# Three-layer graph network with edge messages, normalisation and a final graph convolution

A Trainium2 kernel in raw Bass, and a series of changes to it. Each change is traced through the code, then its result is given.

The kernel treats 50000 nodes as 98 groups (49 pairs, parity `k`) and 12500 edges as 98 tiles, cut into 14 chunks of 7 tiles (7 chunk pairs), over three layers and a final pass with `l` equal to `LAYERS`. The gpsimd engine gathers destination and source rows into `got[k]` through the index tiles `get_ix[k]`, writes destination rows to `HD` and scatters results, while the vector, tensor and scalar engines form messages, sum them per destination and apply the dense layers. After the layers, `group_steps` runs a software pipeline in which a stage of lead d works in step s on group s + d, where group 2i + k is pair i of parity k. The buffers `fs[k]`, `fo[k]` and `fx2[k]` of that pipeline are views of storage that the edge passes use as `sel[k]`, `ea[k]` and `msg[k]`. Only semaphores order the engines: a DMA adds 16 when it completes and a compute instruction adds 1, save one in `edge_stats` that adds 2 to `mix_up[k]`.

## The inputs

The reference program's inputs, by name, type and shape:

~~~text
x: float32 [50000, 128]
src: int32 [12500]
dst: int32 [12500]
edge_attr_128: float32 [12500, 128]
L0_gnn_eps: float32 [3]
L0_gnn_W1: float32 [3, 128, 256]
L0_gnn_b1: float32 [3, 256]
L0_gnn_gamma: float32 [3, 256]
L0_gnn_beta: float32 [3, 256]
L0_gnn_W2: float32 [3, 256, 128]
L0_gnn_b2: float32 [3, 128]
L0_gnn_lin_w: float32 [512, 128]
L0_gnn_lin_b: float32 [128]
L1_gnn_W: float32 [128, 128]
~~~

## The kernel

This version passes the check below. Parts that the changes do not touch are left out, as marked.

~~~python
from contextlib import ExitStack
import concourse.bass as bass
from concourse import mybir
F32 = mybir.dt.float32
I32 = mybir.dt.int32
BF16 = mybir.dt.bfloat16
ALU = mybir.AluOpType
ACT = mybir.ActivationFunctionType
P = 128
D = 128
NODES = 50000
EDGES = 12500
LAYERS = 3
R = 4
GROUP = P * R
GROUPS = -(-NODES // GROUP)
PAIRS = GROUPS // 2
ROWS = GROUPS * GROUP
TAIL_P = (NODES - (GROUPS - 1) * GROUP) // R
TILES = -(-EDGES // P)
TAIL_E = EDGES - (TILES - 1) * P
CT = 7
CPAIRS = TILES // CT // 2
FAR = 1 << 20
INV_N = 1.0 / NODES
EPS = 1e-5
HALVES = ((0, 4), (4, 7))
BATCH_DMAS = 6
XS = GROUPS // (2 * CPAIRS)
X_LAG = 4
BN_STEPS = 14
def steps(eng, end, peeled=1):
    yield from range(peeled)
    with eng.Fori(peeled, end) as i:
        yield i
def group_steps(eng, stages):
    def step(i, k):
        for do, lead in stages:
            t = k + lead
            if not isinstance(i, int) or 0 <= 2 * i + t < GROUPS:
                do(i + t // 2, t % 2)
    head, tail = 3, PAIRS - 1
    step(-1, 1)
    for s in range(2 * head):
        step(s // 2, s % 2)
    with eng.Fori(head, tail) as i:
        step(i, 0)
        step(i, 1)
    for s in range(2 * tail, 2 * tail + 6):
        step(s // 2, s % 2)
def gnn_kernel(nc, x, src, dst, edge_attr, eps, W1, b1, gamma, beta, W2, b2, lin_w, lin_b, Wc, out):
    ds = bass.ds
    H = [None] + [nc.dram_tensor(f"h{l}_rows", [GROUPS, P, R * D], F32).ap() for l in range(1, LAYERS + 1)]
    Z = nc.dram_tensor("z_rows", [GROUPS, P, R * D], F32).ap()
    HD = nc.dram_tensor("h_at_dst", [2 * CPAIRS, P, CT * D], F32).ap()
    GR = nc.dram_tensor("g_rows", [GROUPS, P, R * D], F32).ap()
    LAST = nc.dram_tensor("last_rows_dram", [1, TILES, D], F32).ap()
# ... lines 58 to 60 left out
    BODY = (GROUPS - 1) * GROUP
# ... lines 62 to 66 left out
    with ExitStack() as ctx:
        def sb(name, shape, dt=F32):
            return ctx.enter_context(nc.sbuf_tensor(name, shape, dt))
        def sem(name):
            return ctx.enter_context(nc.semaphore(name))
        def sems(name, n=2):
            return [sem(f"{name}{k}") for k in range(n)]
        def bufs(name, shape, dt=F32):
            return [sb(f"{name}{k}", shape, dt) for k in range(2)]
# ... lines 76 to 116 left out
        A = sb("A", [P, TILES, D])
# ... lines 118 to 149 left out
        psZ = ctx.enter_context(nc.psum_tensor("psZ", [P, 512], F32))
        psU = ctx.enter_context(nc.psum_tensor("psU", [P, 4, 512], F32))
        psH = [ctx.enter_context(nc.psum_tensor(f"psH{k}", [P, 512], F32)) for k in range(2)]
        psG = ctx.enter_context(nc.psum_tensor("psG", [P, 512], F32))
# ... lines 154 to 165 left out
        cross_add = sem("cross_add"); got_used = sems("got_used")
        cross_T = sem("cross_T"); zz_up = sem("zz_up"); zzw = sem("zzw"); zw_up = sem("zw_up"); bn_sums = sem("bn_sums")
        bn_var_up = sem("bn_var_up"); bn_std_up = sem("bn_std_up"); bn_up = sem("bn_up")
        rows_in = sems("rows_in"); z_T = sems("z_T"); zT_up = sems("zT_up")
        u_up = sems("u_up"); v_up = sems("v_up"); h_sum = sems("h_sum"); h_bias = sems("h_bias"); h_up = sems("h_up")
        gram_up = sems("gram_up"); gram_add = sem("gram_add"); stored = sems("stored")
        f_in = sems("f_in"); f_T = sems("f_T"); f_copied = sems("f_copied"); f_lin = sems("f_lin"); f_y = sems("f_y")
        f_stat = sem("f_stat"); f_rec = sem("f_rec"); f_var = sem("f_var"); f_std = sem("f_std"); f_norm = sem("f_norm"); f_norm2 = sem("f_norm2"); f_std2 = sem("f_std2"); f_rec2 = sem("f_rec2"); f_stat2 = sem("f_stat2"); f_var2 = sem("f_var2"); f_x2 = sems("f_x2")
        f_x2T = sems("f_x2T"); f_x2c = sems("f_x2c"); f_w = sems("f_w"); f_g = sems("f_g"); f_s = sems("f_s"); f_o = sems("f_o")
        f_stored = sems("f_stored"); e_out = sem("e_out"); e_stat = sem("e_stat"); e_var = sem("e_var"); e_std = sem("e_std"); e_rec = sem("e_rec"); e_nm = sem("e_nm"); bn_step = sem("bn_step"); out_done = sems("out_done")
        def plain(eng):
            eng.sem_inc(passed, 1)
        block = ctx.enter_context(nc.Block())
        @block.sync
        def _(sp):
            sp.wait_ge(ids_pad, 1)
            whole = (TILES - 1) * P
            for slot, ids in ((0, dst), (2, src)):
                sp.dma_start(id_rows[0:TILES - 1, slot, :], ids[0:whole].rearrange("(t p) -> t p", p=P)).then_inc(ids_in, 16)
# ... lines 185 to 194 left out
            def store_x(c, q):
                sp.wait_ge(x_scaled, c * XS + q + 1)
                sp.dma_start(Z[ds(c * XS + q, 1), :, :].rearrange("o p (r d) -> (o p) r d", r=R), xg[q][:, :, 0:D]).then_inc(z_built[q], 16)
            def pass_x(c, first=False, tail=False):
                for q in range(XS):
                    if q >= X_LAG:
# ... lines 201 to 208 left out
                    if tail and q == XS - 1:
                        sp.dma_start(xg[q][0:TAIL_P, :, 0:D], x_tail).then_inc(x_in[q], 16)
                    else:
                        sp.dma_start(xg[q][:, :, 0:D], x_groups[ds(c * XS + q, 1), :, :, :].rearrange("o p r d -> (o p) r d")).then_inc(x_in[q], 16)
            def load_hd(l, j, k):
                sp.wait_ge(hd_stored[k], 16 * (l * CPAIRS + j + 1))
                plain(sp)
                sp.wait_ge(mix_up[k], 2 * (l * CPAIRS + j))
                sp.wait_ge(msg_up[k], min(l + 1, LAYERS) * CPAIRS)
                sp.dma_start(ea[k][:, :, :], HD[ds(2 * j + k, 1), :, :].rearrange("o p (t d) -> (o p) t d", d=D)).then_inc(hd_in[k], 16)
            def load_ea(l, j, k, last=False):
                sp.wait_ge(msg_up[k], l * CPAIRS + j)
                sp.wait_ge(mix_up[k], 2 * l * CPAIRS)
                c = (2 * j + k) * CT
                if last:
                    sp.dma_start(ea[k][:, 0:CT - 1, :], ea_tiles[:, c:c + CT - 1, :]).then_inc(ea_in[k], 16)
                    sp.dma_start(ea[k][0:TAIL_E, CT - 1, :], edge_attr[(TILES - 1) * P:EDGES, :]).then_inc(ea_tail_in, 16)
                else:
                    sp.dma_start(ea[k][:, :, :], ea_tiles[:, ds(c, CT), :]).then_inc(ea_in[k], 16)
            def load_last_rows(l):
                for k in range(2):
                    sp.wait_ge(a_up[k], 2 * CPAIRS * (l + 1))
                sp.dma_start(LAST, A[P - 1:P, :, :]).then_inc(last_out, 16)
                sp.wait_ge(last_out, 16 * (l + 1))
                sp.dma_start(last_rows[:, :], LAST.rearrange("o t d -> (o t) d")).then_inc(last_in, 16)
            def h_group(y, g, to, done, tail=False):
                if y:
                    sp.dma_start(to, H[y][ds(g, 1), :, :].rearrange("o p (r d) -> (o p) r d", r=R)).then_inc(done, 16)
                elif tail:
                    sp.dma_start(to[0:TAIL_P], x_tail).then_inc(done, 16)
                else:
                    sp.dma_start(to, x_groups[ds(g, 1), :, :, :].rearrange("o p r d -> (o p) r d")).then_inc(done, 16)
            def load_rows(l, n, i):
                for k in range(2):
                    need = sp.value_load(put_need[0:1, k, ds(i, 1)], min_val=16 * CT, max_val=16 * CT * CPAIRS)
                    sp.wait_ge(put_done[k], need + 16 * CT * CPAIRS * l)
                    plain(sp)
                for k in range(2):
                    sp.wait_ge(z_T[k], n)
                    plain(sp)
                    sp.dma_start(z[k][:, :], Z[ds(2 * i + k, 1), :, :].rearrange("o p n -> (o p) n")).then_inc(rows_in[k], 16)
            def store_pair(l, i):
                n = l * PAIRS + i
                for k in range(2):
                    sp.wait_ge(h_up[k], n + 1)
                    sp.dma_start(H[l + 1][ds(2 * i + k, 1), :, :].rearrange("o p (r d) -> (o p) r d", r=R),
                                 hp[k][:, :, :]).then_inc(stored[k], 16)
                    if l < LAYERS - 1:
                        sp.wait_ge(z_new_up[k], n + 1)
                        sp.dma_start(Z[ds(2 * i + k, 1), :, :].rearrange("o p (r d) -> (o p) r d", r=R),
                                     z_new[k][:, :, 0:D]).then_inc(z_stored[k], 16)
# ... lines 260 to 302 left out
            for k in range(2):
                sp.wait_ge(stored[k], 16 * PAIRS * LAYERS)
            def load_f(i, k, last=False):
                if not isinstance(i, int) or i:
                    for half in range(2):
                        sp.wait_ge(f_T[half], 4 * i + 2 * k - 2)
                for y in range(LAYERS + 1):
                    h_group(y, 2 * i + k, fh[k][y], f_in[k], last)
            def store_gs(i, k):
                sp.wait_ge(f_g[k], i + 1)
                sp.dma_start(GR[ds(2 * i + k, 1), :, :].rearrange("o p (r d) -> (o p) r d", r=R), fg[k][:, :, :]).then_inc(f_stored[k], 16)
                sp.wait_ge(f_s[k], i + 1)
                sp.dma_start(Z[ds(2 * i + k, 1), :, :].rearrange("o p (r d) -> (o p) r d", r=R), fs[k]).then_inc(f_stored[k], 16)
            def store_out(i, k, tail=False):
                sp.wait_ge(f_o[k], i + 1)
                if tail:
                    sp.dma_start(out_tail.rearrange("p (r d) -> p r d", r=R), fo[k][0:TAIL_P]).then_inc(f_stored[k], 16)
                else:
                    sp.dma_start(out_groups[ds(2 * i + k, 1), :, :].rearrange("o p (r d) -> (o p) r d", r=R), fo[k]).then_inc(f_stored[k], 16)
            ahead = 7
            for g in range(ahead):
                load_f(g // 2, g % 2)
            for i in steps(sp, (GROUPS - 1 - ahead) // 2):
                for k in range(2):
                    store_gs(i, k)
                    load_f(i + (k + ahead) // 2, (k + ahead) % 2)
                    store_out(i, k)
            for g in range((GROUPS - 1 - ahead) // 2 * 2, GROUPS):
                store_gs(g // 2, g % 2)
                if g + ahead < GROUPS:
                    load_f((g + ahead) // 2, (g + ahead) % 2, last=g + ahead == GROUPS - 1)
                store_out(g // 2, g % 2, tail=g == GROUPS - 1)
            load_last_rows(LAYERS)
            for k in range(2):
                sp.wait_ge(f_stored[k], 48 * PAIRS)
            for j in steps(sp, CPAIRS):
                for k in range(2):
                    load_hd(LAYERS, j, k)
            for k in range(2):
                sp.wait_ge(out_done[k], 16 * CT * CPAIRS)
        @block.gpsimd
        def _(pool):
            taken = [0]
            def after(ins):
                taken[0] += 1
                ins.then_inc(consts, 1)
                pool.wait_ge(consts, taken[0])
            after(pool.memset(id_rows[:, 0, :], FAR))
            after(pool.memset(id_rows[:, 1, :], -1))
# ... lines 352 to 371 left out
            def stage(table, ix, c, done, n):
                pool.tensor_copy(ix[:, :], table[:, ds(c * CT, CT)]).then_inc(done, 1)
                pool.wait_ge(done, n)
                plain(pool)
            def gather(rows, to, ix, done):
                for t in range(CT):
                    pool.indirect_dma_start(to[:, t, :], None, rows, bass.IndirectOffsetOnAxis(ix[:, t:t + 1], 0),
                                            bounds_check=rows.shape[0] - 1, oob_is_err=False).then_inc(done, 16)
            def scatter(rows, ix, target, done):
                for t in range(CT):
                    pool.indirect_dma_start(target, bass.IndirectOffsetOnAxis(ix[:, t:t + 1], 0), rows[:, t, :], None,
                                            bounds_check=NODES - 1, oob_is_err=False).then_inc(done, 16)
            def gather_src(l, j, k, rows):
                if l < LAYERS:
                    pool.wait_ge(hd_stored[k], 16 * CPAIRS * (l + 1))
                    pool.wait_ge(got_used[k], l * CPAIRS + j)
                else:
                    pool.wait_ge(tile_sum[k], l * CPAIRS + j)
                c = 2 * j + k
                stage(src_i, get_ix[k], c, staged_src, l * 2 * CPAIRS + c + 1)
                gather(rows, got[k], get_ix[k], src_in[k])
            def gather_dst(l, j, k, rows):
                c = 2 * j + k
                if l:
                    need = pool.value_load(reach[0:1, ds(c, 1)], min_val=16, max_val=16 * PAIRS)
                    for kk in range(2):
                        if l < LAYERS:
                            pool.wait_ge(z_stored[kk], need + 16 * PAIRS * (l - 1))
                        else:
                            pool.wait_ge(f_stored[kk], need * 3)
                    pool.wait_ge(got_used[k], l * CPAIRS)
                pool.wait_ge(hd_stored[k], 16 * (l * CPAIRS + j))
                plain(pool)
                stage(dst_i, get_ix[k], c, staged_dst, l * 2 * CPAIRS + c + 1)
                gather(rows, got[k], get_ix[k], dst_in[k])
            def store_hd(l, j, k):
                pool.wait_ge(dst_in[k], 16 * CT * (l * CPAIRS + j + 1))
                plain(pool)
                pool.dma_start(HD[ds(2 * j + k, 1), :, :].rearrange("o p (t d) -> (o p) t d", d=D), got[k][:, :, :]).then_inc(hd_stored[k], 16)
            def gather_all_dst(l, rows):
                gather_dst(l, 0, 0, rows)
                gather_dst(l, 0, 1, rows)
                store_hd(l, 0, 0)
                with pool.Fori(1, CPAIRS) as j:
                    gather_dst(l, j, 0, rows)
                    store_hd(l, j - 1, 1)
                    gather_dst(l, j, 1, rows)
                    store_hd(l, j, 0)
            def gather_all_src(l, rows):
                gather_src(l, 0, 0, rows)
                store_hd(l, CPAIRS - 1, 1)
                gather_src(l, 0, 1, rows)
                with pool.Fori(1, CPAIRS) as j:
                    gather_src(l, j, 0, rows)
                    gather_src(l, j, 1, rows)
            def put_rows(l, j, k):
                c = 2 * j + k
                n = l * 2 * CPAIRS + c + 1
                pool.wait_ge(put_done[k], 16 * CT * (l * CPAIRS + j))
                pool.wait_ge(z_rows, n)
                plain(pool)
                pool.tensor_copy(msg[k][:, :, :], A[:, ds(c * CT, CT), :]).then_inc(put_copied, 1)
                stage(put_i, put_ix[k], c, staged_put, n)
                pool.wait_ge(put_copied, n)
                plain(pool)
                scatter(msg[k], put_ix[k], Z_flat, put_done[k])
            pool.wait_ge(dst_ix, 1)
            gather_all_dst(0, x)
            pool.wait_ge(src_ix, 1)
            for l in range(LAYERS):
                for k in range(2):
                    if l:
                        pool.wait_ge(stored[k], 16 * PAIRS * l)
                        pool.wait_ge(z_stored[k], 16 * PAIRS * l)
                gather_all_src(l, H_flat[l])
                if l == 0:
                    for q in range(XS):
                        pool.wait_ge(z_built[q], 16 * 2 * CPAIRS)
                for j in steps(pool, CPAIRS):
                    for k in range(2):
                        put_rows(l, j, k)
                gather_all_dst(l + 1, Z_flat)
            for k in range(2):
                pool.wait_ge(f_stored[k], 48 * PAIRS)
            gather_all_src(LAYERS, GR_flat)
            for j in steps(pool, CPAIRS):
                for k in range(2):
                    c = 2 * j + k
                    pool.wait_ge(out_done[k], 16 * CT * j)
                    plain(pool)
                    stage(put_i, put_ix[k], c, staged_put, LAYERS * 2 * CPAIRS + c + 1)
                    pool.wait_ge(e_out, c + 1)
                    plain(pool)
                    scatter(msg[k], put_ix[k], out, out_done[k])
        @block.vector
        def _(dve):
            taken = [0]
            def after(ins):
                ins.then_inc(dve_step, 1)
                taken[0] += 1
                dve.wait_ge(dve_step, taken[0])
            dve.wait_ge(ids_in, 96)
            for slot, row in ((0, 0), (2, 3)):
# ... lines 475 to 493 left out
            def add_gram(n):
                dve.wait_ge(gram_up[1], n + 1)
                dve.wait_ge(gram_add, n)
                dve.tensor_tensor(gram[:, :], gram[:, :], psG[:, 0:D + 1], ALU.add).then_inc(gram_add, 1)
            dve.wait_ge(ident_up, 1)
            def scale_x(c):
                for q in range(XS):
                    dve.wait_ge(x_in[q], 16 * (c + 1))
                    dve.tensor_scalar(xg[q][:, :, 0:D], xg[q][:, :, 0:D], self_w[:, 0:1], None, ALU.mult).then_inc(x_scaled, 1)
                dve.wait_ge(x_used, (c + 1) * XS)
                dve.wait_ge(x_add, c)
                dve.tensor_tensor(gram[:, :], gram[:, :], psG[:, 0:D + 1], ALU.add).then_inc(x_add, 1)
            def make_msg(l, j, k, last=False):
                n = l * CPAIRS + j
                dve.wait_ge(src_in[k], 16 * CT * (n + 1))
                dve.wait_ge(ea_in[k], 16 * (n + 1))
                if last:
                    dve.wait_ge(ea_tail_in, 16 * (l + 1))
                dve.wait_ge(tile_sum[k], n)
                dve.tensor_tensor(msg[k][:, :, :], got[k][:, :, :], ea[k][:, :, :], ALU.add).then_inc(got_used[k], 1)
                dve.wait_ge(got_used[k], l * CPAIRS + j + 1)
                dve.tensor_scalar(msg[k][:, :, :], msg[k][:, :, :], 0.0, None, ALU.max).then_inc(msg_up[k], 1)
            def make_total(l, j, k):
                dve.wait_ge(carry_sum[k], l * CPAIRS + j + 1)
                for b, (lo, hi) in enumerate(HALVES):
                    ins = dve.tensor_tensor(tot[k][:, lo:hi, :], A[:, ds((2 * j + k) * CT + lo, hi - lo), :],
                                            psU[:, 2 * k + b, 0:(hi - lo) * D].rearrange("p (t d) -> p t d", d=D), ALU.add)
                return ins
            def make_mix(l, j, k):
# ... lines 523 to 525 left out
                if l == 0:
                    dve.tensor_scalar(ea[k][:, :, :], ea[k][:, :, :], self_w[:, 0:1], None, ALU.mult).then_inc(hd_scaled, 1)
                    dve.wait_ge(hd_scaled, c + 1)
                dve.wait_ge(tot_up[k], n + 1)
                dve.scalar_tensor_tensor(mix[k][:, :, 0:D], tot[k][:, :, :], 0.5, ea[k][:, :, :], ALU.mult, ALU.add).then_inc(mixed, 1)
                dve.tensor_tensor(A[:, ds(c * CT, CT), :], tot[k][:, :, :], ea[k][:, :, :], ALU.add).then_inc(z_rows, 1)
                dve.wait_ge(z_rows, l * 2 * CPAIRS + c + 1)
                dve.wait_ge(mixed, l * 2 * CPAIRS + c + 1)
                rep = rep_c[:, ds(c * CT, CT)]
                dve.tensor_tensor(mix[k][:, :, 0:D], mix[k][:, :, 0:D], rep.unsqueeze(2).to_broadcast([P, CT, D]), ALU.mult).then_inc(mix_up[k], 1)
                dve.tensor_copy(mix[k][:, :, D:D + 1], rep.unsqueeze(2)).then_inc(mix_up[k], 1)
            def add_cross(l, j, k):
                n = l * CPAIRS + j
                dve.wait_ge(cross_sum[k], n + 1)
                dve.wait_ge(cross_add, 2 * n + k)
                dve.tensor_tensor(cross[:, :], cross[:, :], psH[k][:, 0:D + 1], ALU.add).then_inc(cross_add, 1)
            def finish_pair(l, n):
                for k in range(2):
                    dve.wait_ge(h_sum[k], n + 1)
                    dve.wait_ge(h_up[k], n)
                    dve.tensor_tensor(hsum[k][:, :, :], psH[k][:, :].rearrange("p (r d) -> p r d", d=D),
                                      b2_bc[:, :, :].to_broadcast([P, R, D]), ALU.add).then_inc(h_bias[k], 1)
                    if l < LAYERS - 1:
                        dve.wait_ge(h_bias[k], n + 1)
                        dve.wait_ge(gram_up[k], n)
                        dve.wait_ge(z_stored[k], 16 * n)
                        dve.tensor_scalar(z_new[k][:, :, 0:D], hsum[k][:, :, :], 0.0, self_w[:, l + 1:l + 2], ALU.max, ALU.mult).then_inc(z_new_up[k], 1)
            dve.wait_ge(w_up, 16)
            after(dve.tensor_scalar(self_w[:, :], eps_in[:, :], 1.0, None, ALU.add))
            def mask_sel(c):
                part = sel_all[:, ds(c * 2 * CT * P, 2 * CT * P)].rearrange("j (t e) -> j t e", e=P)
                mask = later[:, ds(c * 2 * CT, 2 * CT)]
                dve.tensor_tensor(part, part, mask.unsqueeze(2).to_broadcast([TILES, 2 * CT, P]), ALU.mult).then_inc(sel_done, 1)
            def compare(c):
                for u in range(2 * CT):
                    t = c * 2 * CT + u
                    dve.tensor_scalar(eq_all[:, ds(t * P, P)], flat[:, ds(t * P, P)], dst_c[:, ds(t, 1)], None, ALU.is_equal)
# ... lines 563 to 575 left out
            for c in range(2 * CPAIRS):
                after(dve.scalar_tensor_tensor(put_need_f[:, c % 2, :], pair_end_f[:, :], first_dst[:, c:c + 1], put_need_f[:, c % 2, :],
                                               ALU.is_gt, ALU.add))
            dve.tensor_scalar(put_need[:, :, :], put_need_f[:, :, :], 1.0, float(16 * CT), ALU.max, ALU.mult).then_inc(tables, 1)
            for l in range(LAYERS):
                done = [0]
                def step(ins):
                    ins.then_inc(bn_step, 1)
                    done[0] += 1
                    dve.wait_ge(bn_step, l * BN_STEPS + done[0])
                dve.wait_ge(weights_in, 16 * BATCH_DMAS * (l + 1))
                for j in steps(dve, CPAIRS - 1):
# ... lines 588 to 610 left out
                step(dve.memset(cross[:, :], 0.0))
                dve.tensor_scalar(zz[:, :], zz[:, :], INV_N, None, ALU.mult).then_inc(zz_up, 1)
                dve.wait_ge(zzw, l + 1)
                dve.tensor_tensor(zw[:, :], w1[:, :], psZ[:, 0:2 * D], ALU.mult).then_inc(zw_up, 1)
                dve.wait_ge(bn_sums, l + 1)
                step(dve.tensor_copy(bn_mu[:, :], psG[:, 2:4]))
# ... lines 617 to 633 left out
            def rows_stat(i, k, half):
                dve.wait_ge((f_y[k], f_s[k])[half], i + 1)
                for r in range(R):
                    last = dve.bn_stats(fstat[k][:, half, r, :], (fy, fs)[half][k][:, r, :])
                last.then_inc((f_stat, f_stat2)[half], 1)
            def rows_aggregate(i, k, half):
                dve.wait_ge((f_stat, f_stat2)[half], 2 * i + k + 1)
                dve.wait_ge((f_x2[k], f_o[k])[half], i)
                plain(dve)
                for r in range(R):
                    last = dve.bn_aggr(fmv[k][:, half, r, :], fstat[k][:, half, r, :])
                last.then_inc((f_var, f_var2)[half], 1)
            def rows_rstd(i, k, half):
                dve.wait_ge((f_std, f_std2)[half], 2 * i + k + 1)
                dve.reciprocal(fstd[k][:, half, :], fstd[k][:, half, :]).then_inc((f_rec, f_rec2)[half], 1)
            def rows_shift(i, k, half):
                dve.wait_ge((f_rec, f_rec2)[half], 2 * i + k + 1)
                dve.scalar_tensor_tensor(fnm[k][:, half, :], fmv[k][:, half, :, 0], -1.0, fstd[k][:, half, :],
                                         ALU.mult, ALU.mult).then_inc((f_norm, f_norm2)[half], 1)
            def normalize(i, k, half):
                dve.wait_ge((f_norm, f_norm2)[half], 2 * i + k + 1)
                src_t, dst_t, up = ((fy[k], fx2[k], f_x2[k]), (fs[k], fo[k], f_o[k]))[half]
                if half == 0:
                    dve.wait_ge(f_s[k], i)
                    dve.wait_ge(f_x2T[k], i)
                else:
                    dve.wait_ge(f_stored[k], 48 * i)
                for r in range(R):
                    last = dve.tensor_scalar(dst_t[:, r, :], src_t[:, r, :], fstd[k][:, half, r:r + 1], fnm[k][:, half, r:r + 1],
                                             ALU.mult, ALU.add)
                last.then_inc(up, 1)
            def add_bias(i, k):
                dve.wait_ge(f_lin[k], i + 1)
                dve.wait_ge(f_x2[k], i)
                dve.tensor_tensor(fy[k][:, :, :], psU[:, k, :].rearrange("p (r d) -> p r d", d=D),
                                  linb_bc[:, :, :].to_broadcast([P, R, D]), ALU.add).then_inc(f_y[k], 1)
            def add_conv(i, k):
                dve.wait_ge(f_w[k], i + 1)
                dve.wait_ge(f_stored[k], 48 * i)
                dve.tensor_tensor(fs[k], psH[k][:, :].rearrange("p (r d) -> p r d", d=D), fx2[k], ALU.add).then_inc(f_s[k], 1)
            def of(do, half):
                return lambda i, k: do(i, k, half)
            group_steps(dve, ((of(rows_rstd, 0), -1), (add_conv, -3), (of(rows_shift, 0), -1), (of(rows_rstd, 1), -4),
                              (of(rows_stat, 1), -3), (of(normalize, 0), -1), (of(rows_shift, 1), -4), (of(rows_aggregate, 1), -3),
                              (add_bias, 0), (of(normalize, 1), -4), (of(rows_stat, 0), 0), (of(rows_aggregate, 0), 0)))
            def edge_stats(j, k):
                n = 2 * j + k
                if not (isinstance(j, int) and j == 0):
                    dve.wait_ge(e_out, n - 1)
                dve.wait_ge(carry_sum[k], LAYERS * CPAIRS + j + 1)
                for b, (lo, hi) in enumerate(HALVES):
# ... lines 685 to 691 left out
                for t in range(CT):
                    last = dve.bn_stats(estat[k][:, t, :], mix[k][:, t, 0:D])
                last.then_inc(e_stat, 1)
                dve.wait_ge(e_stat, n + 1)
                plain(dve)
                for t in range(CT):
                    last = dve.bn_aggr(emv[k][:, t, :], estat[k][:, t, :])
                last.then_inc(e_var, 1)
            def edge_norm(j, k):
                n = 2 * j + k
                dve.wait_ge(e_std, n + 1)
                dve.reciprocal(estd[k][:, :], estd[k][:, :]).then_inc(e_rec, 1)
                dve.wait_ge(e_rec, n + 1)
                dve.scalar_tensor_tensor(enm[k][:, :], emv[k][:, :, 0], -1.0, estd[k][:, :], ALU.mult, ALU.mult).then_inc(e_nm, 1)
                dve.wait_ge(e_nm, n + 1)
                dve.wait_ge(out_done[k], 16 * CT * j)
                for t in range(CT):
                    last = dve.tensor_scalar(msg[k][:, t, :], mix[k][:, t, 0:D], estd[k][:, t:t + 1], enm[k][:, t:t + 1], ALU.mult, ALU.add)
                last.then_inc(e_out, 1)
            edge_stats(0, 0)
            for j in steps(dve, CPAIRS - 1):
                edge_stats(j, 1)
                edge_norm(j, 0)
                edge_stats(j + 1, 0)
                edge_norm(j, 1)
# ... lines 717 to 720 left out
        def _(pe):
# ... lines 722 to 728 left out
            def gram_pair(n, tail):
                pe.wait_ge(gram_add, n)
                for k in range(2):
                    pe.wait_ge(z_new_up[k], n + 1)
                    parts = TAIL_P if tail and k == 1 else P
                    for r in range(R):
                        last = pe.matmul(psG[:, 0:D + 1], z_new[k][0:parts, r, 0:D], z_new[k][0:parts, r, 0:D + 1],
                                         start=k == 0 and r == 0, stop=k == 1 and r == R - 1)
                    last.then_inc(gram_up[k], 1)
            def x_gram_sums(c, tail=False):
                pe.wait_ge(x_add, c)
                for q in range(XS):
                    pe.wait_ge(x_scaled, c * XS + q + 1)
                    parts = TAIL_P if tail and q == XS - 1 else P
                    for r in range(R):
                        last = pe.matmul(psG[:, 0:D + 1], xg[q][0:parts, r, 0:D], xg[q][0:parts, r, 0:D + 1],
                                         start=q == 0 and r == 0, stop=q == XS - 1 and r == R - 1)
                    last.then_inc(x_used, 1)
            def tile_sums(l, j, k, final=False):
                n = l * CPAIRS + j
                if final:
                    pe.wait_ge(src_in[k], 16 * CT * (n + 1))
                else:
                    pe.wait_ge(msg_up[k], n + 1)
                pe.wait_ge(sel_up[k], l * 2 * CPAIRS + j + 1)
                pe.wait_ge(a_up[k], 2 * n)
                rows = got[k] if final else msg[k]
                for t in range(CT):
                    last = pe.matmul(psU[:, 2 * k + t // 4, (t % 4) * D:(t % 4 + 1) * D], sel[k][:, t * P:(t + 1) * P], rows[:, t, :],
                                     start=True, stop=True)
                last.then_inc(tile_sum[k], 1)
            def carry_sums(l, j, k):
                pe.wait_ge(sel_up[k], l * 2 * CPAIRS + CPAIRS + j + 1)
                for t in range(CT):
                    last = pe.matmul(psU[:, 2 * k + t // 4, (t % 4) * D:(t % 4 + 1) * D], sel[k][0:TILES, t * P:(t + 1) * P],
                                     last_rows[:, :], start=True, stop=True)
                last.then_inc(carry_sum[k], 1)
            def cross_sums(l, j, k):
                n = l * CPAIRS + j
                pe.wait_ge(mix_up[k], 2 * (n + 1))
                pe.wait_ge(cross_add, 2 * n)
                for t in range(CT):
                    last = pe.matmul(psH[k][:, 0:D + 1], tot[k][:, t, :], mix[k][:, t, 0:D + 1], start=t == 0, stop=t == CT - 1)
                last.then_inc(cross_sum[k], 1)
            def transposes(n, k):
                pe.wait_ge(rows_in[k], 16 * (n + 1))
                pe.wait_ge(zT_up[1 - k], n + k)
                for r in range(R):
                    last = pe.transpose(psZ[:, r * P:(r + 1) * P], z[k][:, r * D:(r + 1) * D], ident[:, :])
                last.then_inc(z_T[k], 1)
            def up(n, k):
                pe.wait_ge(zT_up[k], n + 1)
                for c in range(2):
                    pe.wait_ge(v_up[k], 2 * n + c if c == 0 else 2 * n)
                    pe.matmul(psU[:, 2 * k + c, :], w1[:, c * D:(c + 1) * D], zT[k][:, :], start=True, stop=True).then_inc(u_up[k], 1)
            def down(n, k):
                pe.wait_ge(v_up[k], 2 * n + 2)
                pe.wait_ge(h_bias[k], n)
                for r in range(R):
                    for c in range(2):
                        last = pe.matmul(psH[k][:, r * D:(r + 1) * D], vT[k][:, c, r * P:(r + 1) * P], w2[:, c, :],
                                         start=c == 0, stop=c == 1)
                last.then_inc(h_sum[k], 1)
            for c in steps(pe, CPAIRS + 1):
                x_gram_sums(c)
            for l in range(LAYERS):
# ... lines 795 to 817 left out
                pe.wait_ge(zz_up, l + 1)
                pe.matmul(psZ[:, 0:2 * D], zz[:, :], w1[:, :], start=True, stop=True).then_inc(zzw, 1)
                pe.wait_ge(zw_up, l + 1)
                for c in range(2):
# ... lines 822 to 848 left out
            def transpose_h(i, k, ys):
                pe.wait_ge(f_in[k], 64 * (i + 1))
                for y in ys:
                    bank = (psZ, psG)[y % 2]
                    pe.wait_ge(f_copied[y % 2], 4 * i + 2 * k + y // 2)
                    for r in range(R):
                        last = pe.transpose(bank[:, r * P:(r + 1) * P], fh[k][y][:, r, :], ident[:, :])
                    last.then_inc(f_T[y % 2], 1)
            def linear(i, k):
                for half in range(2):
                    pe.wait_ge(f_copied[half], 4 * i + 2 * k + 2)
                pe.wait_ge(f_y[k], i)
                for r in range(R):
                    for y in range(LAYERS + 1):
                        last = pe.matmul(psU[:, k, r * D:(r + 1) * D], fT[k][:, 4 * y + r, :], lin[:, y, :],
                                         start=y == 0, stop=y == LAYERS)
                last.then_inc(f_lin[k], 1)
            def transpose_x2(i, k):
                pe.wait_ge(f_x2[k], i + 1)
                pe.wait_ge(f_x2c[k], i)
                for r in range(R):
                    last = pe.transpose(psU[:, 2 + k, r * P:(r + 1) * P], fx2[k][:, r, :], ident[:, :])
                last.then_inc(f_x2T[k], 1)
            def convolve(i, k):
                pe.wait_ge(f_x2c[k], i + 1)
                pe.wait_ge(f_s[k], i)
                pe.wait_ge(f_g[k], i)
                for r in range(R):
                    last = pe.matmul(psH[k][:, r * D:(r + 1) * D], fx2T[k][:, r * P:(r + 1) * P], wcT[:, :], start=True, stop=True)
                last.then_inc(f_w[k], 1)
            group_steps(pe, ((lambda i, k: transpose_h(i, k, (0, 1)), 1), (transpose_x2, -2), (lambda i, k: transpose_h(i, k, (2, 3)), 1),
                             (linear, 0), (convolve, -2)))
            for j in steps(pe, CPAIRS):
                for k in range(2):
                    tile_sums(LAYERS, j, k, final=True)
            pe.wait_ge(last_in, 16 * (LAYERS + 1))
            for k in range(2):
                pe.wait_ge(a_up[k], 2 * CPAIRS * (LAYERS + 1))
            for j in steps(pe, CPAIRS):
                for k in range(2):
                    pe.wait_ge(tot_up[k], LAYERS * CPAIRS + j)
                    carry_sums(LAYERS, j, k)
        @block.scalar
        def _(act):
            def edge_chunk(l, j, k):
                n = l * CPAIRS + j
                c = (2 * j + k) * CT
                act.wait_ge(tile_sum[k], n)
                act.wait_ge(carry_sum[k], l * CPAIRS)
                act.copy(sel[k][:, :], eq_all[:, ds(c * P, CT * P)]).then_inc(sel_up[k], 1)
                act.wait_ge(tile_sum[k], n + 1)
                for b, (lo, hi) in enumerate(HALVES):
                    act.copy(A[:, ds(c + lo, hi - lo), :], psU[:, 2 * k + b, 0:(hi - lo) * D].rearrange("p (t d) -> p t d", d=D)).then_inc(a_up[k], 1)
            def carry_chunk(l, j, k):
                act.wait_ge(sel_done, CPAIRS)
                act.wait_ge(tile_sum[k], (l + 1) * CPAIRS)
                act.wait_ge(carry_sum[k], l * CPAIRS + j)
                act.copy(sel[k][0:TILES, :], sel_all[:, ds((2 * j + k) * CT * P, CT * P)]).then_inc(sel_up[k], 1)
            def copy_z(n, k):
                act.wait_ge(z_T[k], n + 1)
                act.wait_ge(u_up[k], 2 * n)
                act.copy(zT[k][:, :], psZ[:, :]).then_inc(zT_up[k], 1)
            def relu_u(n, k):
                for c in range(2):
                    act.wait_ge(u_up[k], 2 * n + c + 1)
                    act.wait_ge(h_sum[k], n)
                    act.activation(vT[k][:, c, :], psU[:, 2 * k + c, :], ACT.Relu, bias=bn_bias[:, c:c + 1],
                                   scale=bn_scale[:, c:c + 1]).then_inc(v_up[k], 1)
            def relu_h(l, n, k):
                act.wait_ge(h_bias[k], n + 1)
                act.wait_ge(stored[k], 16 * n)
                act.activation(hp[k][:, :, :], hsum[k][:, :, :], ACT.Relu).then_inc(h_up[k], 1)
# ... lines 921 to 947 left out
            def root(i, k, half):
                act.wait_ge((f_var, f_var2)[half], 2 * i + k + 1)
                act.activation(fstd[k][:, half, :], fmv[k][:, half, :, 1], ACT.Sqrt, bias=eps_c[:, :]).then_inc((f_std, f_std2)[half], 1)
            def copy_h(i, k):
                act.wait_ge(f_lin[k], i)
                for y in range(LAYERS + 1):
                    act.wait_ge(f_T[y % 2], 4 * i + 2 * k + y // 2 + 1)
                    act.copy(fT[k][:, 4 * y:4 * y + 4, :], (psZ, psG)[y % 2][:, :].rearrange("p (r d) -> p r d", d=D)).then_inc(f_copied[y % 2], 1)
            def copy_x2(i, k):
                act.wait_ge(f_x2T[k], i + 1)
                act.wait_ge(f_w[k], i)
                act.copy(fx2T[k][:, :], psU[:, 2 + k, :]).then_inc(f_x2c[k], 1)
            def copy_g(i, k):
                act.wait_ge(f_w[k], i + 1)
                act.wait_ge(f_s[k], i + 1)
                act.wait_ge(f_stored[k], 48 * i)
                act.copy(fg[k][:, :, :], psH[k][:, :].rearrange("p (r d) -> p r d", d=D)).then_inc(f_g[k], 1)
            group_steps(act, ((copy_h, 1), (lambda i, k: root(i, k, 0), -1), (lambda i, k: root(i, k, 1), -4), (copy_x2, -2),
                              (copy_g, -3)))
            for k in range(2):
                act.wait_ge(f_stored[k], 48 * PAIRS)
            for j in steps(act, CPAIRS):
                for k in range(2):
                    edge_chunk(LAYERS, j, k)
            for j in steps(act, CPAIRS):
                for k in range(2):
                    carry_chunk(LAYERS, j, k)
                    act.wait_ge(e_var, 2 * j + k + 1)
                    act.activation(estd[k][:, :], emv[k][:, :, 1], ACT.Sqrt, bias=eps_c[:, :]).then_inc(e_std, 1)
_INS = ["x", "src", "dst", "edge_attr_128", "L0_gnn_eps", "L0_gnn_W1", "L0_gnn_b1", "L0_gnn_gamma", "L0_gnn_beta",
        "L0_gnn_W2", "L0_gnn_b2", "L0_gnn_lin_w", "L0_gnn_lin_b", "L1_gnn_W"]
def kernel(**inputs):
# ... lines 980 to 985 left out
    for name in _INS:
        a = _np.ascontiguousarray(inputs[name])
        arrays[f"in_{name}"] = a
        args.append(nc.dram_tensor(f"in_{name}", a.shape, _mybir.dt.from_np(a.dtype), kind="ExternalInput").ap())
    result = nc.dram_tensor("out_rows", (NODES, D), F32, kind="ExternalOutput").ap()
# ... lines 991 to 994 left out
~~~

## The check

Each version is built for the chip and then run in the instruction-level simulator with its race detector on. The run must end, and the outputs must be finite and agree with the reference within bounds. A version can fail by a data race (a PSUM bank conflict among them), a semaphore race, a deadlock, NaN or inf, wrong values, a read of memory that it has not written, or a refusal by the build. The simulator fills memory that was never written with NaN and refuses most reads of bytes that still belong to an earlier tile.

## Change 1, to the kernel above

~~~diff
--- before.py
+++ after.py
@@ -383,14 +383,15 @@
                                             bounds_check=NODES - 1, oob_is_err=False).then_inc(done, 16)
             def gather_src(l, j, k, rows):
                 if l < LAYERS:
-                    pool.wait_ge(hd_stored[k], 16 * CPAIRS * (l + 1))
+                    pool.wait_ge(hd_stored[k], 16 * (CPAIRS * (l + 1) - 1))
                     pool.wait_ge(got_used[k], l * CPAIRS + j)
                 else:
+                    pool.wait_ge(hd_stored[k], 16 * (CPAIRS * (l + 1) - 1))
                     pool.wait_ge(tile_sum[k], l * CPAIRS + j)
                 c = 2 * j + k
                 stage(src_i, get_ix[k], c, staged_src, l * 2 * CPAIRS + c + 1)
                 gather(rows, got[k], get_ix[k], src_in[k])
-            def gather_dst(l, j, k, rows):
+            def gather_dst(l, j, k, rows, last=False):
                 c = 2 * j + k
                 if l:
                     need = pool.value_load(reach[0:1, ds(c, 1)], min_val=16, max_val=16 * PAIRS)
@@ -399,7 +400,10 @@
                             pool.wait_ge(z_stored[kk], need + 16 * PAIRS * (l - 1))
                         else:
                             pool.wait_ge(f_stored[kk], need * 3)
-                    pool.wait_ge(got_used[k], l * CPAIRS)
+                if last and l == LAYERS:
+                    pool.wait_ge(tile_sum[k], (l + 1) * CPAIRS)
+                elif l or last:
+                    pool.wait_ge(got_used[k], (l + last) * CPAIRS)
                 pool.wait_ge(hd_stored[k], 16 * (l * CPAIRS + j))
                 plain(pool)
                 stage(dst_i, get_ix[k], c, staged_dst, l * 2 * CPAIRS + c + 1)
@@ -412,18 +416,20 @@
                 gather_dst(l, 0, 0, rows)
                 gather_dst(l, 0, 1, rows)
                 store_hd(l, 0, 0)
-                with pool.Fori(1, CPAIRS) as j:
+                with pool.Fori(1, CPAIRS - 1) as j:
                     gather_dst(l, j, 0, rows)
                     store_hd(l, j - 1, 1)
                     gather_dst(l, j, 1, rows)
                     store_hd(l, j, 0)
-            def gather_all_src(l, rows):
-                gather_src(l, 0, 0, rows)
-                store_hd(l, CPAIRS - 1, 1)
-                gather_src(l, 0, 1, rows)
-                with pool.Fori(1, CPAIRS) as j:
-                    gather_src(l, j, 0, rows)
-                    gather_src(l, j, 1, rows)
+                store_hd(l, CPAIRS - 2, 1)
+            def gather_all_src(l, rows, rows_dst):
+                for j in steps(pool, CPAIRS):
+                    for k in range(2):
+                        gather_src(l, j, k, rows)
+                for k in range(2):
+                    gather_dst(l, CPAIRS - 1, k, rows_dst, last=True)
+                for k in range(2):
+                    store_hd(l, CPAIRS - 1, k)
             def put_rows(l, j, k):
                 c = 2 * j + k
                 n = l * 2 * CPAIRS + c + 1
@@ -443,7 +449,7 @@
                     if l:
                         pool.wait_ge(stored[k], 16 * PAIRS * l)
                         pool.wait_ge(z_stored[k], 16 * PAIRS * l)
-                gather_all_src(l, H_flat[l])
+                gather_all_src(l, H_flat[l], Z_flat if l else x)
                 if l == 0:
                     for q in range(XS):
                         pool.wait_ge(z_built[q], 16 * 2 * CPAIRS)
@@ -453,7 +459,7 @@
                 gather_all_dst(l + 1, Z_flat)
             for k in range(2):
                 pool.wait_ge(f_stored[k], 48 * PAIRS)
-            gather_all_src(LAYERS, GR_flat)
+            gather_all_src(LAYERS, GR_flat, Z_flat)
             for j in steps(pool, CPAIRS):
                 for k in range(2):
                     c = 2 * j + k
@@ -876,8 +882,8 @@
                 for r in range(R):
                     last = pe.matmul(psH[k][:, r * D:(r + 1) * D], fx2T[k][:, r * P:(r + 1) * P], wcT[:, :], start=True, stop=True)
                 last.then_inc(f_w[k], 1)
-            group_steps(pe, ((lambda i, k: transpose_h(i, k, (0, 1)), 1), (transpose_x2, -2), (lambda i, k: transpose_h(i, k, (2, 3)), 1),
-                             (linear, 0), (convolve, -2)))
+            group_steps(pe, ((lambda i, k: transpose_h(i, k, (0, 1)), 1), (convolve, -3), (lambda i, k: transpose_h(i, k, (2, 3)), 1),
+                             (transpose_x2, -2), (linear, 0)))
             for j in steps(pe, CPAIRS):
                 for k in range(2):
                     tile_sums(LAYERS, j, k, final=True)
~~~

The change gathers each layer's last pair of destination chunks after all its source gathers, lowers the `hd_stored` wait in `gather_src` to match, and reorders the PE stages in `group_steps`. Two things are to be checked: whether every source read of `got[k]` is complete before the last `gather_dst` overwrites it, and whether the new PE order leaves no circular wait with the vector and scalar stages.

In layers 0 to 2 the reader of `got[k]` is `make_msg`. Its add raises `got_used[k]` seven times a layer and runs only once `src_in[k]` is at `16 * CT * (n + 1)`. The last `gather_dst` waits for 7(l + 1), so every read is over and every source gather is done with `get_ix[k]`. In the final pass `tile_sums` is the reader, and `tile_sum[k]` is awaited at 28. `gather_src` asks for 7(l + 1) - 1 stores, and that many have been issued by the end of `gather_all_dst`. `load_hd` waits for all seven `msg_up[k]` of the layer, so no message depends on the delayed rows.

In step s `convolve` takes group s - 3. Its `copy_x2` ran in step s - 1, and its `f_s[k]` and `f_g[k]` come from group s - 5 in step s - 2. `transpose_x2` needs `normalize` from step s - 1, and `linear` needs copies from step s - 1. Within a step the tensor engine waits only for the first two copies of `copy_h`, whose transposes it has already issued. No wait points forward, so no circle forms.

Verdict: it passes the check.

Result: the version passed the check.

## Change 2, on top of change 1

~~~diff
--- before.py
+++ after.py
@@ -172,7 +172,7 @@
         f_in = sems("f_in"); f_T = sems("f_T"); f_copied = sems("f_copied"); f_lin = sems("f_lin"); f_y = sems("f_y")
         f_stat = sem("f_stat"); f_rec = sem("f_rec"); f_var = sem("f_var"); f_std = sem("f_std"); f_norm = sem("f_norm"); f_norm2 = sem("f_norm2"); f_std2 = sem("f_std2"); f_rec2 = sem("f_rec2"); f_stat2 = sem("f_stat2"); f_var2 = sem("f_var2"); f_x2 = sems("f_x2")
         f_x2T = sems("f_x2T"); f_x2c = sems("f_x2c"); f_w = sems("f_w"); f_g = sems("f_g"); f_s = sems("f_s"); f_o = sems("f_o")
-        f_stored = sems("f_stored"); e_out = sem("e_out"); e_stat = sem("e_stat"); e_var = sem("e_var"); e_std = sem("e_std"); e_rec = sem("e_rec"); e_nm = sem("e_nm"); bn_step = sem("bn_step"); out_done = sems("out_done")
+        f_stored = sems("f_stored"); o_stored = sems("o_stored"); e_out = sem("e_out"); e_stat = sem("e_stat"); e_var = sem("e_var"); e_std = sem("e_std"); out_put = sems("out_put"); bn_step = sem("bn_step")
         def plain(eng):
             eng.sem_inc(passed, 1)
         block = ctx.enter_context(nc.Block())
@@ -316,9 +316,9 @@
             def store_out(i, k, tail=False):
                 sp.wait_ge(f_o[k], i + 1)
                 if tail:
-                    sp.dma_start(out_tail.rearrange("p (r d) -> p r d", r=R), fo[k][0:TAIL_P]).then_inc(f_stored[k], 16)
+                    sp.dma_start(out_tail.rearrange("p (r d) -> p r d", r=R), fo[k][0:TAIL_P]).then_inc(o_stored[k], 16)
                 else:
-                    sp.dma_start(out_groups[ds(2 * i + k, 1), :, :].rearrange("o p (r d) -> (o p) r d", r=R), fo[k]).then_inc(f_stored[k], 16)
+                    sp.dma_start(out_groups[ds(2 * i + k, 1), :, :].rearrange("o p (r d) -> (o p) r d", r=R), fo[k]).then_inc(o_stored[k], 16)
             ahead = 7
             for g in range(ahead):
                 load_f(g // 2, g % 2)
@@ -334,12 +334,13 @@
                 store_out(g // 2, g % 2, tail=g == GROUPS - 1)
             load_last_rows(LAYERS)
             for k in range(2):
-                sp.wait_ge(f_stored[k], 48 * PAIRS)
+                sp.wait_ge(f_stored[k], 32 * PAIRS)
+                sp.wait_ge(o_stored[k], 16 * PAIRS)
             for j in steps(sp, CPAIRS):
                 for k in range(2):
                     load_hd(LAYERS, j, k)
             for k in range(2):
-                sp.wait_ge(out_done[k], 16 * CT * CPAIRS)
+                sp.wait_ge(out_put[k], 16 * CT * CPAIRS)
         @block.gpsimd
         def _(pool):
             taken = [0]
@@ -399,7 +400,7 @@
                         if l < LAYERS:
                             pool.wait_ge(z_stored[kk], need + 16 * PAIRS * (l - 1))
                         else:
-                            pool.wait_ge(f_stored[kk], need * 3)
+                            pool.wait_ge(f_stored[kk], need * 2)
                 if last and l == LAYERS:
                     pool.wait_ge(tile_sum[k], (l + 1) * CPAIRS)
                 elif l or last:
@@ -458,17 +459,18 @@
                         put_rows(l, j, k)
                 gather_all_dst(l + 1, Z_flat)
             for k in range(2):
-                pool.wait_ge(f_stored[k], 48 * PAIRS)
+                pool.wait_ge(f_stored[k], 32 * PAIRS)
+                pool.wait_ge(o_stored[k], 16 * PAIRS)
             gather_all_src(LAYERS, GR_flat, Z_flat)
             for j in steps(pool, CPAIRS):
                 for k in range(2):
                     c = 2 * j + k
-                    pool.wait_ge(out_done[k], 16 * CT * j)
+                    pool.wait_ge(out_put[k], 16 * CT * j)
                     plain(pool)
                     stage(put_i, put_ix[k], c, staged_put, LAYERS * 2 * CPAIRS + c + 1)
                     pool.wait_ge(e_out, c + 1)
                     plain(pool)
-                    scatter(msg[k], put_ix[k], out, out_done[k])
+                    scatter(msg[k], put_ix[k], out, out_put[k])
         @block.vector
         def _(dve):
             taken = [0]
@@ -663,7 +665,7 @@
                     dve.wait_ge(f_s[k], i)
                     dve.wait_ge(f_x2T[k], i)
                 else:
-                    dve.wait_ge(f_stored[k], 48 * i)
+                    dve.wait_ge(o_stored[k], 16 * i)
                 for r in range(R):
                     last = dve.tensor_scalar(dst_t[:, r, :], src_t[:, r, :], fstd[k][:, half, r:r + 1], fnm[k][:, half, r:r + 1],
                                              ALU.mult, ALU.add)
@@ -675,7 +677,8 @@
                                   linb_bc[:, :, :].to_broadcast([P, R, D]), ALU.add).then_inc(f_y[k], 1)
             def add_conv(i, k):
                 dve.wait_ge(f_w[k], i + 1)
-                dve.wait_ge(f_stored[k], 48 * i)
+                dve.wait_ge(f_stored[k], 32 * i)
+                dve.wait_ge(f_o[k], i)
                 dve.tensor_tensor(fs[k], psH[k][:, :].rearrange("p (r d) -> p r d", d=D), fx2[k], ALU.add).then_inc(f_s[k], 1)
             def of(do, half):
                 return lambda i, k: do(i, k, half)
@@ -706,11 +709,11 @@
             def edge_norm(j, k):
                 n = 2 * j + k
                 dve.wait_ge(e_std, n + 1)
-                dve.reciprocal(estd[k][:, :], estd[k][:, :]).then_inc(e_rec, 1)
-                dve.wait_ge(e_rec, n + 1)
-                dve.scalar_tensor_tensor(enm[k][:, :], emv[k][:, :, 0], -1.0, estd[k][:, :], ALU.mult, ALU.mult).then_inc(e_nm, 1)
-                dve.wait_ge(e_nm, n + 1)
-                dve.wait_ge(out_done[k], 16 * CT * j)
+                dve.reciprocal(estd[k][:, :], estd[k][:, :]).then_inc(f_rec, 1)
+                dve.wait_ge(f_rec, GROUPS + n + 1)
+                dve.scalar_tensor_tensor(enm[k][:, :], emv[k][:, :, 0], -1.0, estd[k][:, :], ALU.mult, ALU.mult).then_inc(f_norm, 1)
+                dve.wait_ge(f_norm, GROUPS + n + 1)
+                dve.wait_ge(out_put[k], 16 * CT * j)
                 for t in range(CT):
                     last = dve.tensor_scalar(msg[k][:, t, :], mix[k][:, t, 0:D], estd[k][:, t:t + 1], enm[k][:, t:t + 1], ALU.mult, ALU.add)
                 last.then_inc(e_out, 1)
@@ -966,12 +969,13 @@
             def copy_g(i, k):
                 act.wait_ge(f_w[k], i + 1)
                 act.wait_ge(f_s[k], i + 1)
-                act.wait_ge(f_stored[k], 48 * i)
+                act.wait_ge(f_stored[k], 32 * i)
                 act.copy(fg[k][:, :, :], psH[k][:, :].rearrange("p (r d) -> p r d", d=D)).then_inc(f_g[k], 1)
             group_steps(act, ((copy_h, 1), (lambda i, k: root(i, k, 0), -1), (lambda i, k: root(i, k, 1), -4), (copy_x2, -2),
                               (copy_g, -3)))
             for k in range(2):
-                act.wait_ge(f_stored[k], 48 * PAIRS)
+                act.wait_ge(f_stored[k], 32 * PAIRS)
+                act.wait_ge(f_o[k], PAIRS)
             for j in steps(act, CPAIRS):
                 for k in range(2):
                     edge_chunk(LAYERS, j, k)
~~~

The change counts output stores on a new `o_stored`, renames `out_done` to `out_put`, and has `edge_norm` count on `f_rec` and `f_norm`. Two things are to be checked: whether the `f_stored`, `o_stored` and `f_o` waits together cover every access to `fs`, `fg` and `fo` before that storage is reused, and whether `f_rec` and `f_norm` stand at exactly `GROUPS` when `edge_norm` begins.

For each pair and parity `store_gs` adds 32 to `f_stored[k]` and `store_out` adds 16 to `o_stored[k]`. The `GR` store of pair i follows `copy_g`, which waits for `add_conv` of pair i, which waits for `32 * i`. So 32i is reached only when both stores of every earlier pair are complete, which frees `fg` and ends the `Z` stores' reads of `fs`. The other late reader of `fs`, `normalize` with half 1, is covered by `f_o[k]` at i. `fo` is rewritten at `16 * i`, which is i output stores. At the end the scalar engine waits for 1568 and for `f_o[k]` at 49, and SP and gpsimd for 1568 and 784: all stores and all reads.

`f_rec` is raised by `rows_rstd` and `f_norm` by `rows_shift`, both with half 0; half 1 uses `f_rec2` and `f_norm2`. Lead -1 visits groups 0 to 97 once, in steps 1 to 98, giving 98 each. `rows_shift` and `normalize` have awaited every one of those increments, so `GROUPS + n + 1` is met only by the chunk's own instruction.

Verdict: it passes the check.

Result: the version passed the check.

## Change 3, to the kernel above

~~~diff
--- before.py
+++ after.py
@@ -383,14 +383,15 @@
                                             bounds_check=NODES - 1, oob_is_err=False).then_inc(done, 16)
             def gather_src(l, j, k, rows):
                 if l < LAYERS:
-                    pool.wait_ge(hd_stored[k], 16 * CPAIRS * (l + 1))
+                    pool.wait_ge(hd_stored[k], 16 * (CPAIRS * (l + 1) - 1))
                     pool.wait_ge(got_used[k], l * CPAIRS + j)
                 else:
+                    pool.wait_ge(hd_stored[k], 16 * (CPAIRS * (l + 1) - 1))
                     pool.wait_ge(tile_sum[k], l * CPAIRS + j)
                 c = 2 * j + k
                 stage(src_i, get_ix[k], c, staged_src, l * 2 * CPAIRS + c + 1)
                 gather(rows, got[k], get_ix[k], src_in[k])
-            def gather_dst(l, j, k, rows):
+            def gather_dst(l, j, k, rows, last=False):
                 c = 2 * j + k
                 if l:
                     need = pool.value_load(reach[0:1, ds(c, 1)], min_val=16, max_val=16 * PAIRS)
~~~

The change lowers the `hd_stored` wait in `gather_src` by one store, adds that wait to the final-layer branch, and gives `gather_dst` an unused `last` parameter. Two things are to be checked: whether the last `store_hd` has finished reading `got[k]` before the first source gather overwrites it, and whether the new final-layer wait is always met by stores issued earlier on the same engine.

`store_hd(l, CPAIRS - 1, k)` reads `got[k]`. It is issued before `gather_src(l, 0, k)`, after its own wait for `dst_in[k]`, so the rows have landed and `get_ix[k]` is free. The lowered threshold, 16(7l + 6), does not include that store. What is left is a DMA read followed by a DMA write, both issued by gpsimd on the one SWDGE queue and both spanning 128 partitions, which the descriptor swizzle spreads over the 16 engines by partition number, so a partition's bytes stay on one engine. The Trainium skill's page "DMA: Bandwidth & Descriptors" states that within one queue of one engine, an earlier descriptor has finished reading when a later one completes. The gather's rows therefore land after the store has read those partitions. The final pass of the kernel above already relied on this, with no `hd_stored` wait in `gather_src`.

In the final pass the threshold is 16 * 27 = 432. Layers 0 to 2 issue seven stores per parity, 21 in all. `gather_all_dst(3)` issues seven more for parity 0 and six for parity 1, all before the first `gather_src`. `gather_dst(3, 6, k)` has already waited for the same 432, so the new wait cannot block. The parameter `last` is read nowhere.

Verdict: it passes the check.

Result: the version passed the check.

## Change 4, on top of change 2

~~~diff
--- before.py
+++ after.py
@@ -678,7 +678,6 @@
             def add_conv(i, k):
                 dve.wait_ge(f_w[k], i + 1)
                 dve.wait_ge(f_stored[k], 32 * i)
-                dve.wait_ge(f_o[k], i)
                 dve.tensor_tensor(fs[k], psH[k][:, :].rearrange("p (r d) -> p r d", d=D), fx2[k], ALU.add).then_inc(f_s[k], 1)
             def of(do, half):
                 return lambda i, k: do(i, k, half)
~~~

The change removes the wait on `f_o[k]` from `add_conv`, leaving the waits on `f_w[k]` and `f_stored[k]`. Two things are to be checked: whether the preceding pair's `normalize` with `half` 1 is ordered as finished reading `fs[k]` before `add_conv` overwrites it, and whether `f_stored[k]` at `32 * i` shows that the earlier `Z` store has finished reading `fs[k]`.

`add_conv` writes `fs[k]` for group g in step g + 3, and `normalize` with half 1 reads it for group g - 2 late in step g + 2. In the loop, `rows_stat` and `rows_aggregate` with half 0 stand between them. The `f_stat` wait of `rows_aggregate` shows that the vector queue, a strict FIFO, has completed past the reads. Those stages have lead 0 and end with group 97. In step 98 they are absent, so `normalize` of group 94 is the last vector work there. Step 99 has no `rows_rstd` with half 0 and opens with `add_conv` of group 96, pair 48, on the same `fs[0]`. Its `f_w[0]` wait leads back only to vector work of step 97.

`f_stored[0]` at 32 * 48 = 1536 counts the `GR` and `Z` stores of pairs 0 to 47, and pair 48 cannot store before this `add_conv`. So the `Z` store has read `fs[0]`. Those stores waited for `f_g` and `f_s`, and SP waits for `f_o[0]` at 48 only after them, in `store_out`, so they say nothing of this `normalize`. Its reads of `fs[0]` and the overwriting `add_conv` have no semaphore between them: a data race.

Verdict: it fails with a data race.

Result: the version failed with a data race.

~~~text
RaceCondition: Single-core race (core 0)
WRITE(sel0) without proper synchronization with prior op READ(sel0) which is DVE instruction #4188, but this WRITE is only synchronized with DVE instructions through #4183.
Prior Instruction I-5777 : DVE TensorScalarPtr wait:S[o_stored0]>=752 out=[dt.float32@ea0_set:[[896, 128], [1, 128]]] in=[dt.float32@sel0_set:[[896, 128], [1, 128]], dt.float32@fstd0_set+4:[[8, 128], [1, 1]], dt.float32@fnm0_set+4:[[8, 128], [1, 1]]] op0=AluOpType.mult reverse0=False op1=AluOpType.add reverse1=False apply_transpose=False is_tensor_scalar_addr=False is_scalar_tensor_tensor=False is_tensor_tensor_scan=False negate_second_output=False 
[cut]
~~~

## Change 5, on top of change 1

~~~diff
--- before.py
+++ after.py
@@ -882,8 +882,8 @@
                 for r in range(R):
                     last = pe.matmul(psH[k][:, r * D:(r + 1) * D], fx2T[k][:, r * P:(r + 1) * P], wcT[:, :], start=True, stop=True)
                 last.then_inc(f_w[k], 1)
-            group_steps(pe, ((lambda i, k: transpose_h(i, k, (0, 1)), 1), (convolve, -3), (lambda i, k: transpose_h(i, k, (2, 3)), 1),
-                             (transpose_x2, -2), (linear, 0)))
+            group_steps(pe, ((lambda i, k: transpose_h(i, k, (0, 1)), 1), (transpose_x2, -2), (lambda i, k: transpose_h(i, k, (2, 3)), 1),
+                             (linear, 0), (convolve, -2)))
             for j in steps(pe, CPAIRS):
                 for k in range(2):
                     tile_sums(LAYERS, j, k, final=True)
~~~

The change returns the PE stages in `group_steps` to `transpose_x2` before `linear`, with `convolve` last at lead -2. Two things are to be checked: whether `convolve` can wait for `f_x2c[k]` of the same step without a circular wait against `copy_h` and `copy_x2`, and whether `psH[k]` is fully read by `add_conv` and `copy_g` before `convolve` writes it again.

In step s the tensor engine runs `transpose_h` for y 0 and 1 of group s + 1, `transpose_x2` of s - 2, `transpose_h` for y 2 and 3, `linear` of s, then `convolve` of s - 2. `convolve` waits for `copy_x2` of s - 2, which the scalar engine reaches in the same step after `copy_h` of s + 1 and two `root` calls. `copy_h` needs both `transpose_h` calls, issued earlier in this step, and `linear` of s - 1. The `root` calls need `rows_aggregate` results from vector step s - 1. `copy_x2` needs the `transpose_x2` already issued and `convolve` of s - 4. None of these waits for `convolve` of s - 2, and `add_conv` of that group runs a step later, so the chain ends.

`psH[k]` has two readers for each group, `add_conv`, which raises `f_s[k]`, and `copy_g`, which raises `f_g[k]`. `convolve` of pair i waits for both at i, so the reads of pair i - 1 are complete before it writes. `copy_g` also waits for `f_s[k]` at i + 1, so those two reads follow one another.

Verdict: it passes the check.

Result: the version passed the check.

## Change 6, to the kernel above

~~~diff
--- before.py
+++ after.py
@@ -876,8 +876,8 @@
                 for r in range(R):
                     last = pe.matmul(psH[k][:, r * D:(r + 1) * D], fx2T[k][:, r * P:(r + 1) * P], wcT[:, :], start=True, stop=True)
                 last.then_inc(f_w[k], 1)
-            group_steps(pe, ((lambda i, k: transpose_h(i, k, (0, 1)), 1), (transpose_x2, -2), (lambda i, k: transpose_h(i, k, (2, 3)), 1),
-                             (linear, 0), (convolve, -2)))
+            group_steps(pe, ((lambda i, k: transpose_h(i, k, (0, 1)), 1), (convolve, -3), (lambda i, k: transpose_h(i, k, (2, 3)), 1),
+                             (transpose_x2, -2), (linear, 0)))
             for j in steps(pe, CPAIRS):
                 for k in range(2):
                     tile_sums(LAYERS, j, k, final=True)
@@ -960,12 +960,13 @@
             def copy_g(i, k):
                 act.wait_ge(f_w[k], i + 1)
                 act.wait_ge(f_s[k], i + 1)
-                act.wait_ge(f_stored[k], 48 * i)
+                act.wait_ge(f_stored[k], 32 * i)
                 act.copy(fg[k][:, :, :], psH[k][:, :].rearrange("p (r d) -> p r d", d=D)).then_inc(f_g[k], 1)
             group_steps(act, ((copy_h, 1), (lambda i, k: root(i, k, 0), -1), (lambda i, k: root(i, k, 1), -4), (copy_x2, -2),
                               (copy_g, -3)))
             for k in range(2):
-                act.wait_ge(f_stored[k], 48 * PAIRS)
+                act.wait_ge(f_stored[k], 32 * PAIRS)
+                act.wait_ge(f_o[k], PAIRS)
             for j in steps(act, CPAIRS):
                 for k in range(2):
                     edge_chunk(LAYERS, j, k)
~~~

The change reorders the PE stages in `group_steps`, lowers two scalar-engine `f_stored` waits to 32 per pair, and adds a final `f_o` wait. Two things are to be checked: whether `copy_g`'s waits together ensure the earlier `GR` store has finished reading `fg[k]`, with `f_stored` rising 48 per pair, and whether `edge_chunk` starts only after all users of storage it overwrites have finished.

`f_stored[k]` here still rises by 48 a pair: `GR`, `Z` and output store. The threshold `32 * i` of `copy_g` alone falls short, since from i = 3 it lies below the 48i - 32 that would include the previous `GR` store. But `copy_g` also waits for `f_s[k]` at i + 1, raised by `add_conv` of pair i, which waited for `f_stored[k]` at `48 * i`. All three stores of pair i - 1 are therefore complete, and `fg[k]` is free.

After the pipeline the scalar engine waits for `32 * PAIRS` = 1568 and for `f_o[k]` at 49, whereas all stores together give 2352. `f_o[0]` at 49 means that `normalize` of pair 48 with half 1 is done, and that one waited for `f_stored[0]` at 48 * 48 = 2304. The last pair's own stores lie above this count. Its `GR` store accounts for 16 and its `Z` store, which reads `fs[0]`, for the next 16, to 2336. `edge_chunk(LAYERS, 0, 0)` then copies `eq_all` into `sel[0]`, the storage under `fs[0]`, with no wait that covers that `Z` store. The store's read races with the write.

Verdict: it fails with a data race.

Result: the version failed with a data race.

~~~text
RaceCondition: Single-core race (core 0)
WRITE(sel0) without proper synchronization with prior op READ(sel0) that updates f_stored0 to 2336, but this WRITE only waited on f_stored0 >= 2304. The prior op is SDMA packets on HWDGE queue of SP (qSPDynamicHW) engines 0,1,2,3,4,5,6,7,8,9,10,11,12,13,14,15 (#1783 on engine 0).
Prior Instruction I-1604 :  SP DMACopy wait:S[f_s0]>=49 out=[dt.float32@z_rows_set+6291456:[[512, 128], [1, 512]]] in=[dt.float32@sel0_set:[[896, 128], [1, 512]]] queue=qSPDynamicHW mode=Copy oob_is_err=True cce_op=AluOpType.bypass single_packet=False ant_dge_precooked=True  update:S[f_stored0]+=16
Current Instruction I-8870 : ACT TensorCopy wait:S[carry_sum0]>=21 out=[dt.float32@sel0_set:[[896, 128], [1, 896]]] in=[dt.bfloat16@eq_all_set:[[12544, 128], [1, 896]]]  update:S[sel_up0]++1
~~~

## Change 7, on top of change 2

~~~diff
--- before.py
+++ after.py
@@ -172,7 +172,7 @@
         f_in = sems("f_in"); f_T = sems("f_T"); f_copied = sems("f_copied"); f_lin = sems("f_lin"); f_y = sems("f_y")
         f_stat = sem("f_stat"); f_rec = sem("f_rec"); f_var = sem("f_var"); f_std = sem("f_std"); f_norm = sem("f_norm"); f_norm2 = sem("f_norm2"); f_std2 = sem("f_std2"); f_rec2 = sem("f_rec2"); f_stat2 = sem("f_stat2"); f_var2 = sem("f_var2"); f_x2 = sems("f_x2")
         f_x2T = sems("f_x2T"); f_x2c = sems("f_x2c"); f_w = sems("f_w"); f_g = sems("f_g"); f_s = sems("f_s"); f_o = sems("f_o")
-        f_stored = sems("f_stored"); o_stored = sems("o_stored"); e_out = sem("e_out"); e_stat = sem("e_stat"); e_var = sem("e_var"); e_std = sem("e_std"); out_put = sems("out_put"); bn_step = sem("bn_step")
+        f_stored = sems("f_stored"); o_stored = sems("o_stored"); e_out = sem("e_out"); e_stat = sem("e_stat"); e_var = sem("e_var"); e_std = sem("e_std"); e_rec = sem("e_rec"); e_nm = sem("e_nm"); bn_step = sem("bn_step")
         def plain(eng):
             eng.sem_inc(passed, 1)
         block = ctx.enter_context(nc.Block())
@@ -340,7 +340,7 @@
                 for k in range(2):
                     load_hd(LAYERS, j, k)
             for k in range(2):
-                sp.wait_ge(out_put[k], 16 * CT * CPAIRS)
+                sp.wait_ge(o_stored[k], 16 * PAIRS + 16 * CT * CPAIRS)
         @block.gpsimd
         def _(pool):
             taken = [0]
@@ -465,12 +465,12 @@
             for j in steps(pool, CPAIRS):
                 for k in range(2):
                     c = 2 * j + k
-                    pool.wait_ge(out_put[k], 16 * CT * j)
+                    pool.wait_ge(o_stored[k], 16 * PAIRS + 16 * CT * j)
                     plain(pool)
                     stage(put_i, put_ix[k], c, staged_put, LAYERS * 2 * CPAIRS + c + 1)
                     pool.wait_ge(e_out, c + 1)
                     plain(pool)
-                    scatter(msg[k], put_ix[k], out, out_put[k])
+                    scatter(msg[k], put_ix[k], out, o_stored[k])
         @block.vector
         def _(dve):
             taken = [0]
@@ -678,7 +678,6 @@
             def add_conv(i, k):
                 dve.wait_ge(f_w[k], i + 1)
                 dve.wait_ge(f_stored[k], 32 * i)
-                dve.wait_ge(f_o[k], i)
                 dve.tensor_tensor(fs[k], psH[k][:, :].rearrange("p (r d) -> p r d", d=D), fx2[k], ALU.add).then_inc(f_s[k], 1)
             def of(do, half):
                 return lambda i, k: do(i, k, half)
@@ -709,11 +708,11 @@
             def edge_norm(j, k):
                 n = 2 * j + k
                 dve.wait_ge(e_std, n + 1)
-                dve.reciprocal(estd[k][:, :], estd[k][:, :]).then_inc(f_rec, 1)
-                dve.wait_ge(f_rec, GROUPS + n + 1)
-                dve.scalar_tensor_tensor(enm[k][:, :], emv[k][:, :, 0], -1.0, estd[k][:, :], ALU.mult, ALU.mult).then_inc(f_norm, 1)
-                dve.wait_ge(f_norm, GROUPS + n + 1)
-                dve.wait_ge(out_put[k], 16 * CT * j)
+                dve.reciprocal(estd[k][:, :], estd[k][:, :]).then_inc(e_rec, 1)
+                dve.wait_ge(e_rec, n + 1)
+                dve.scalar_tensor_tensor(enm[k][:, :], emv[k][:, :, 0], -1.0, estd[k][:, :], ALU.mult, ALU.mult).then_inc(e_nm, 1)
+                dve.wait_ge(e_nm, n + 1)
+                dve.wait_ge(o_stored[k], 16 * PAIRS + 16 * CT * j)
                 for t in range(CT):
                     last = dve.tensor_scalar(msg[k][:, t, :], mix[k][:, t, 0:D], estd[k][:, t:t + 1], enm[k][:, t:t + 1], ALU.mult, ALU.add)
                 last.then_inc(e_out, 1)
@@ -975,7 +974,6 @@
                               (copy_g, -3)))
             for k in range(2):
                 act.wait_ge(f_stored[k], 32 * PAIRS)
-                act.wait_ge(f_o[k], PAIRS)
             for j in steps(act, CPAIRS):
                 for k in range(2):
                     edge_chunk(LAYERS, j, k)
~~~

The change counts the final scatters on `o_stored` instead of `out_put`, restores `e_rec` and `e_nm`, and drops two `f_o` waits. Two things are to be checked: whether `normalize` with `half` 1 is ordered before `add_conv` or `edge_chunk` overwrites storage it uses, and whether `o_stored[k]` reaches each `16 * PAIRS + 16 * CT * j` threshold only when the output stores and earlier scatters are complete.

`normalize` with half 1 reads `fs[k]` of group g - 2 in step g + 2, and `add_conv` of group g overwrites it in step g + 3. Up to step 97, `rows_aggregate` with half 0 follows that `normalize`, and its `f_stat` wait proves the reads complete. Groups end at 97, so step 98 has no such stage, and `normalize` of group 94 is followed directly by `add_conv` of group 96 on `fs[0]`. That `add_conv` waits for `f_w[0]`, which leads back to vector work of step 97, and for `f_stored[0]` at 1536, whose stores SP issued before it waited for `f_o[0]` at 48. The reads of `fs[0]` are unordered with the write.

`edge_chunk` itself stays ordered. `f_stored[1]` at 1568 implies `store_out` of group 96, which waited for `f_o[0]` at 49; the `sel[1]` copy follows source gathers issued after `o_stored[1]` was 784.

`o_stored[k]` is at 784 from 49 output stores before any scatter is issued, and the thresholds count 112 for each chunk on top of that. The race on `fs[0]` in `add_conv` remains.

Verdict: it fails with a data race.

Result: the version failed with a data race.

~~~text
RaceCondition: Single-core race (core 0)
WRITE(sel0) without proper synchronization with prior op READ(sel0) which is DVE instruction #4188, but this WRITE is only synchronized with DVE instructions through #4183.
Prior Instruction I-5779 : DVE TensorScalarPtr wait:S[o_stored0]>=752 out=[dt.float32@ea0_set:[[896, 128], [1, 128]]] in=[dt.float32@sel0_set:[[896, 128], [1, 128]], dt.float32@fstd0_set+4:[[8, 128], [1, 1]], dt.float32@fnm0_set+4:[[8, 128], [1, 1]]] op0=AluOpType.mult reverse0=False op1=AluOpType.add reverse1=False apply_transpose=False is_tensor_scalar_addr=False is_scalar_tensor_tensor=False is_tensor_tensor_scan=False negate_second_output=False 
[cut]
~~~
